# A change to a kernel

A Trainium2 kernel in raw Bass. Each change is traced through the code before it is run; then its result is given, and at the end why.

## The inputs

From the reference program:

~~~python
kernel_name = 'mk_conv_attn_hybrid_d2_conv_nchw96_8a6215'
~~~

The reference program's inputs, by name, type and shape:

~~~text
x: float32 [16, 96, 64, 64]
L0_conv_in_proj_w: float32 [384, 96]
L0_conv_conv2d_w: float32 [192, 1, 3, 3]
L0_conv_m_in_proj_w: float32 [384, 192]
L0_conv_m_conv1d_w: float32 [192, 1, 3]
L0_conv_m_conv1d_b: float32 [192]
L0_conv_m_x_proj_w: float32 [44, 192]
L0_conv_m_dt_proj_w: float32 [192, 12]
L0_conv_m_dt_proj_b: float32 [192]
L0_conv_m_A_log: float32 [192, 16]
L0_conv_m_D: float32 [192]
L0_conv_m_out_proj_w: float32 [192, 192]
L0_conv_out_proj_w: float32 [96, 192]
L1_attn_w1: float32 [192, 96]
L1_attn_bn1_gamma: float32 [192]
L1_attn_bn1_beta: float32 [192]
L1_attn_bn1_mean: float32 [192]
L1_attn_bn1_var: float32 [192]
L1_attn_r: float32 [192, 192]
L1_attn_i: float32 [192, 192]
L1_attn_rb: float32 [192]
L1_attn_ib: float32 [192]
L1_attn_w2: float32 [96, 192]
L1_attn_bn2_gamma: float32 [96]
L1_attn_bn2_beta: float32 [96]
L1_attn_bn2_mean: float32 [96]
L1_attn_bn2_var: float32 [96]
L1_ffn_W1: float32 [384, 96]
L1_ffn_b1: float32 [384]
L1_ffn_W2: float32 [96, 384]
L1_ffn_b2: float32 [96]
~~~

## The kernel

This version passes the check below. Parts that the changes do not touch are left out, as marked.

~~~python
import concourse.bass as bass
from concourse import mybir
from contextlib import ExitStack
F32 = mybir.dt.float32
F16 = mybir.dt.float16
F8 = mybir.dt.float8e5
ALU = mybir.AluOpType
ACT = mybir.ActivationFunctionType
B, C, H, W = 16, 96, 64, 64
L = H * W
DI = 2 * C
NS = 16
G = B // 2
TC = 512
NCH = L // TC
RUNS = G * NCH
# ... lines 17 to 19 left out
UN = 24
GN_EPS, LN_EPS, BN_EPS = 1e-5, 1e-5, 1e-5
class Steps:
    def __init__(self, sem, names):
        self.sem, self.names = sem, names.split()
    def after(self, run, name):
        return run * len(self.names) + (self.names.index(name) + 1)
def wait(eng, sem, value):
    if isinstance(value, int) and value <= 0:
        return
    eng.wait_ge(sem, value)
def stand_apart(eng, passed):
    eng.sem_inc(passed, 1)
def wait_step(eng, steps, run, name):
    wait(eng, steps.sem, steps.after(run, name))
def group_norm_stage(nc, x, group_mean, xn):
    CB = 512
    with ExitStack() as ctx:
        def sb(name, shape, dt=F32):
            return ctx.enter_context(nc.sbuf_tensor(name, shape, dt))
# ... lines 40 to 54 left out
        passed = ctx.enter_context(nc.semaphore("gn_passed"))
# ... lines 56 to 60 left out
        V = Steps(ctx.enter_context(nc.semaphore("gn_dve")), "stats mv gm dev vv rs norm")
# ... lines 62 to 71 left out
        def _(sp):
            sp.dma_start(gmat[:, :], group_mean).then_inc(s_const, 16)
            def load(g, b):
                wait_step(sp, V, g * 2 + (b - 2), "norm")
# ... lines 76 to 82 left out
        def _(dve):
            dve.wait_ge(s_zero, 2)
            def batch(g, b):
# ... lines 86 to 89 left out
                last.then_inc(V.sem, 1)
                wait_step(dve, V, r, "stats")
                stand_apart(dve, passed)
                nc.vector.bn_aggr(mv[:, b, :], stats[:, b, :, :]).then_inc(V.sem, 1)
                dve.wait_ge(pe_mean, r + 1)
                nc.vector.tensor_copy(gm[:, b, :], ps_m[:, 0:1]).then_inc(V.sem, 1)
                wait_step(dve, V, r, "gm")
                nc.vector.tensor_tensor(dev[:, b, :], mv[:, b, 0:1], gm[:, b, :], ALU.subtract).then_inc(V.sem, 1)
                wait_step(dve, V, r, "dev")
                nc.vector.scalar_tensor_tensor(vv[:, b, :], dev[:, b, :], dev[:, b, :], mv[:, b, 1:2],
                                               ALU.mult, ALU.add).then_inc(V.sem, 1)
                dve.wait_ge(act_sd, r + 1)
                nc.vector.reciprocal(rs[:, b, :], sd[:, b, :]).then_inc(V.sem, 1)
                wait_step(dve, V, r, "rs")
                wait(dve, s_store[b], g * (16 * NCH))
                nc.vector.tensor_scalar(padded[:, b, 1:H + 1, 1:W + 1],
                                        xg[:, b, :].rearrange("c (h w) -> c h w", h=H),
                                        gm[:, b, :], rs[:, b, :], ALU.subtract, ALU.mult).then_inc(V.sem, 1)
            pairs(dve, batch)
        @block.tensor
        def _(pe):
            pe.wait_ge(s_const, 16)
            def batch(g, b):
                r = g * 2 + b
                wait_step(pe, V, r, "mv")
                nc.tensor.matmul(ps_m[:, 0:1], gmat[:, :], mv[:, b, 0:1], start=True, stop=True).then_inc(pe_mean, 1)
                wait_step(pe, V, r, "vv")
# ... lines 117 to 119 left out
        def _(act):
            act.wait_ge(s_zero, 2)
            def batch(g, b):
# ... lines 123 to 125 left out
                wait_step(act, V, r, "norm")
# ... lines 127 to 129 left out
                       .then_inc(s_store[b], 16)
            pairs(act, batch)
            for b in range(2):
# ... lines 133 to 153 stand in the diff
        wmo = sb("wmo", [128, 6, 128])
        wout = sb("wout", [128, 3, C])
        xpw = sb("xpw", [128, 2, 64])
        dtw = sb("dtw", [128, 2, 128])
        cols = sb("cols", [128, 3, 6])
# ... lines 159 to 170 stand in the diff
        b_t = sb("b_t", [128, 2, 2, TC])
        c_t = sb("c_t", [128, 2, 2, TC])
# ... lines 173 to 183 stand in the diff
        p = sb("p", [128, NPR, 2, TC])
        ot = sb("ot", [C, 2, TC])
        ps_x = ctx.enter_context(nc.psum_tensor("ps_x", [128, 2, 2, TC], F32))
# ... lines 187 to 191 left out
        passed = sem("passed")
        with nc.Block() as block:
            @block.sync
            def _(sp):
                todo = [(win, "win"), (wgate, "wgate"), (wm, "wm"), (wmo, "wmo"), (wout, "wout"), (xpw, "xpw"),
# ... lines 197 to 202 left out
                sp.dma_start(taps[:, :, :], w["conv"].to_broadcast([C, 9, DI])).then_inc(s_w, 16)
                sp.wait_ge(s_w, 14 * 16)
            @block.vector
            def _(dve):
                dve.wait_ge(s_w, 14 * 16)
                for t in range(9):
                    nc.vector.tensor_tensor(taps[:, t, :], taps[:, t, :], win[:, :], ALU.mult)
                for n in range(3):
                    for k in range(3):
                        nc.vector.tensor_scalar(cdiag[:, n, k, :], ident[:, :], cols[:, n, k:k + 1], None, ALU.mult)
                nc.vector.memset(hst[:, :], 0.0)
                nc.vector.memset(xh[:, :, :], 0.0)
# ... lines 215 to 219 left out
                act.wait_ge(s_set, 1)
                nc.scalar.mul(av, av, -1.0).then_inc(s_set, 1)
        xin_in = [sem("xin_in_even"), sem("xin_in_odd")]
        bc_stored = sem("bc_stored")
        bc_in = sem("bc_in")
        dt_stored = sem("dt_stored")
        dt_in = [sem(f"dt_in{i}") for i in range(NDT)]
        dx_stored = sem("dx_stored")
        dx_in = [sem(f"dx_in{i}") for i in range(NDX)]
        u_pool = sem("u_pool")
        stored = sem("stored")
        x_ready = sem("x_ready")
        y_summed = sem("y_summed")
        da_ready = sem("da_ready")
        u_ready = sem("u_ready")
        h_ready = sem("h_ready")
        hst_kept = sem("hst_kept")
        y_out = sem("y_out")
        p_ready = sem("p_ready")
        yz_ready = sem("yz_ready")
# ... lines 240 to 251 stand in the diff
        def all_runs(eng, body):
            body(-2, 0, 0, 0, True, False, False, False)
# ... lines 254 to 264 left out
        with nc.Block() as block:
            @block.sync
            def _(sp):
# ... lines 268 to 286 stand in the diff
                        U = r * UN + s
                        if conv and s == 0:
# ... lines 289 to 337 stand in the diff
            @block.tensor
            def _(pe):
# ... lines 340 to 342 left out
                def conv_product(par, n):
# ... lines 344 to 349 left out
                    else:
                        out, weights = bank_b[64 * b:64 * b + 64], taps[:, tap, 128:DI]
# ... lines 352 to 364 left out
                def conv1d(out, n):
                    for k in range(3):
                        ins = mm(out, cdiag[:, n, k, :], xh[:, n, k:k + TC], k == 0, k == 2)
                    ins.then_inc(PE.sem, 1)
                def gate(out, par, tile):
# ... lines 370 to 372 left out
                    mm(out[0:64], wgate[:, 128:DI], win_[:, 0, 1:1 + ROWS, 1:1 + W], True, True)
                    return mm(out[64:128], wgate[:, 128:DI], win_[:, 1, 1:1 + ROWS, 1:1 + W], True, True)
                def body(r, par, t, k, conv, pre, S, post):
                    i1, q, nx = r + 1, r - 1, 1 - par
                    for s in range(UN):
# ... lines 378 to 395 stand in the diff
                                if tile == 1 and post:
                                    wait_step(pe, ACQ, q, "ot1")
                                if tile == 1 and pre:
# ... lines 399 to 405 stand in the diff
                            ins.then_inc(y_summed, 1)
                        if pre:
                            if s == 1:
                                wait_step(pe, AX, i1, "xa2")
                                mix01((bank_a, bank_b), wm[:, 0], xa, PE).then_inc(PE.sem, 1)
                            if s == 2:
                                wait_step(pe, AC, i1, "xm0")
                                mix2(bank_a, wm[:, 0], xa).then_inc(PE.sem, 1)
# ... lines 414 to 419 left out
                            if s == 5:
                                wait_step(pe, AC, i1 - 1, "gs2")
# ... lines 422 to 424 left out
                        if post and s == 6:
# ... lines 426 to 428 left out
                            else:
                                wait_step(pe, AC, RUNS - 1, "gs2")
                                wait_step(pe, ACQ, q - 1, "ot1")
                            mix01((bank_b, ps_y[:, nx, :]), wmo, zs[:, nx], PEQ).then_inc(PEQ.sem, 1)
                        if pre and s == 7:
# ... lines 434 to 437 left out
                            mm(bank_a[64:128], xpw[64:128, 1, :], xs[64:128, nx, 2, :], False, True).then_inc(PE.sem, 1)
                        if post and s == 7:
                            wait_step(pe, DVQ, q, "yg0")
                            mix2(bank_b, wmo, zs[:, nx]).then_inc(PEQ.sem, 1)
# ... lines 442 to 450 left out
                        if pre:
                            if s == 8:
                                if post:
                                    wait_step(pe, DVQ, q, "yg2")
                                wait_step(pe, AC, i1, "xp")
                                mm(bank_a, dtw[32:64, 0, :], xp[32:64, :], True, True).then_inc(PE.sem, 1)
                                mm(bank_b, dtw[96:128, 0, :], xp[96:128, :], True, True).then_inc(PE.sem, 1)
                            if s == 9:
                                wait_step(pe, AC, i1, "re0")
                                mm(bank_a[0:64], dtw[32:64, 1, 0:64], xp[32:64, :], True, True)
                                mm(bank_a[64:128], dtw[96:128, 1, 0:64], xp[96:128, :], True, True).then_inc(PE.sem, 1)
                            if s == 10:
                                wait_step(pe, AC, i1, "re2")
                                mix01((bank_b, bank_a), wm[:, 1], xa, PE).then_inc(PE.sem, 1)
                            if s == 12:
                                wait_step(pe, AC, i1, "zs0")
# ... lines 467 to 476 stand in the diff
                            if s == 14:
                                pe.wait_ge(xin_in[k], t * 16 + 16)
                            for n in range(CONV_AT[s - 14], CONV_AT[s - 13]):
                                if n == 0:
                                    wait_step(pe, AC, i1, "zs2")
                                if n == 9:
                                    wait_step(pe, AC, i1, "gs0")
                                if n == 18:
                                    wait_step(pe, AX, r + 2, "xa0")
                                conv_product(par, n)
# ... lines 487 to 493 stand in the diff
                      .then_inc(hst_kept, 1)
                def silu(out, in_, bias=0.0):
                    return nc.scalar.activation(out, in_, ACT.Silu, bias=bias)
                def body(r, par, t, k, conv, pre, S, post):
                    i1, q, nx = r + 1, r - 1, 1 - par
# ... lines 499 to 508 stand in the diff
                            if s >= 2:
                                keep_states(s - 2, par)
                            elif not (isinstance(r, int) and r == 0):
                                keep_states(UN + s - 2, 1 - par)
                        if pre:
                            if s == 0:
                                wait_step(act, PC, i1, "cv2")
                                wait_step(act, PE, i1 - 1, "z2")
                                silu(xa[:, 2, :], bank_b).then_inc(AX.sem, 1)
# ... lines 518 to 523 stand in the diff
                                    wait_step(act, AC, i1, "hist")
                                for n in ((0, 1), (2,))[s - 1]:
                                    wait_step(act, PE, i1, f"xm{n}")
                                    nc.scalar.activation(xh[:, n, 2:TC + 2], (bank_a, bank_b, bank_a)[n], ACT.Copy)\
                                      .then_inc(AC.sem, 1)
                            if s == 5:
                                if post:
                                    act.wait_ge(yz_ready, r * 3)
                                for n in T:
                                    wait_step(act, PE, i1, f"c{n}")
                                    silu(xs[:, nx, n, :], (bank_b, bank_a, ps_y[:, nx, :])[n], cols[:, n, 3:4])\
                                        .then_inc(AC.sem, 1)
                            if s == 7:
                                wait_step(act, PE, i1, "xp")
                                wait_step(act, PE, i1 - 1, "dt2")
                                wait(act, bc_stored, 32 * i1)
                                nc.scalar.activation(xp[:, :], bank_a, ACT.Copy).then_inc(AC.sem, 1)
                        if post and s in (8, 9):
                            n = s - 8
                            wait_step(act, PEQ, q, f"op{n}")
                            wait(act, stored, q * 16 + 16)
                            nc.scalar.activation(ot[:, n, :], ps_y[0:C, nx, :], ACT.Copy).then_inc(ACQ.sem, 1)
# ... lines 546 to 554 stand in the diff
                                    nc.scalar.activation(ab[:, n, :], src, ACT.Abs, bias=cols[:, n, 5:6])\
                                      .then_inc(AC.sem, 1)
                                    nc.scalar.activation(dt_[:, n, :], src, ACT.Relu, bias=cols[:, n, 5:6])\
                                      .then_inc(AC.sem, 1)
# ... lines 559 to 566 stand in the diff
                                for n in ZG_AT[s]:
                                    if n == 0:
# ... lines 569 to 572 left out
                                    silu((zs, gs)[n // 3][:, nx, n % 3, :],
                                         (bank_b, bank_a, bank_b, bank_a, ps_y[:, par, :], ps_y[:, par, :])[n])\
                                        .then_inc(AC.sem, 1)
                        if conv:
                            for n in range(2):
                                if s == XA_AT[n]:
                                    wait_step(act, PC, r + 2, f"cv{n}")
                                    wait_step(act, PE, i1, "z2")
                                    silu(xa[:, n, :], (bank_b, bank_a)[n]).then_inc(AX.sem, 1)
                        if (pre and (s in (0, 5) or s in ZG_AT)) or (conv and s in XA_AT):
# ... lines 583 to 585 left out
            def _(dve):
                def body(r, par, t, k, conv, pre, S, post):
                    i1, q, nx = r + 1, r - 1, 1 - par
                    for s in range(UN):
                        U = r * UN + s
                        if pre and s == 0:
                            at = keep_v[:, i1 // 2, i1 % 2, :] if isinstance(i1, int) else keep_v[:, t - 1 + k, 1 - k, :]
                            nc.vector.tensor_copy(keepcol[:, nx, :], at).then_inc(DV.sem, 1)
# ... lines 594 to 608 stand in the diff
                                  .then_inc(u_ready, 1)
                            wait(dve, da_ready, U + 1)
                            wait(dve, p_ready, U - (NH - 1))
                            wait(dve, hst_kept, U - (NH - 1))
                            for j in range(2):
                                if not by_pool(s):
                                    wait(dve, u_ready, 2 * done + (j + 1))
                                ins = nc.vector.tensor_tensor_scan(
# ... lines 617 to 623 stand in the diff
                                nc.vector.scalar_tensor_tensor(
                                    xs[:, pv, tile, :], xs[:, pv, tile, :], cols[:, tile, 4:5],
                                    ps_y[:, (3 * pv + tile) % 2, :], ALU.mult, ALU.add).then_inc(y_out, 1)
                        if post:
                            for n in {6: (0, 1), 7: (2,)}.get(s, ()):
                                wait_step(dve, PEQ, q, f"mo{n}")
# ... lines 630 to 649 stand in the diff
            def _(pool):
                def tt(out, a, b, op):
                    return nc.gpsimd.tensor_tensor(out, a, b, op)
                def body(r, par, t, k, conv, pre, S, post):
                    i1, q, nx = r + 1, r - 1, 1 - par
                    for s in range(UN):
# ... lines 656 to 688 stand in the diff
        sp.dma_start(tile, src).then_inc(sem, 16)
    return 16 * len(pairs)
# ... lines 691 to 703 left out
def spectrum_in_stage(nc, x, delta, w, spec):
    NJ = NF // NCH
    with ExitStack() as ctx:
        def sb(name, shape, dt=F32):
            return ctx.enter_context(nc.sbuf_tensor(name, shape, dt))
        def sem(name):
            return ctx.enter_context(nc.semaphore(name))
        def pb(name, shape):
            return ctx.enter_context(nc.psum_tensor(name, shape, F32))
# ... lines 713 to 732 left out
        passed = sem("b1_passed")
# ... lines 734 to 789 left out
        def _(dve):
# ... lines 791 to 793 left out
            nc.vector.tensor_tensor(bn[:, 0, :], bn[:, 0, :], bn[:, 3, :], ALU.mult).then_inc(s_set, 1)
            dve.wait_ge(s_set, 5)
            nc.vector.tensor_tensor(w1[0:C, :], w1[0:C, :], bn[0:C, 0, :], ALU.mult).then_inc(s_set, 1)
            nc.vector.tensor_tensor(bn[:, 2, :], bn[:, 2, :], bn[:, 0, :], ALU.mult).then_inc(s_set, 1)
            dve.wait_ge(s_set, 7)
            nc.vector.tensor_tensor(w1[C:C + 1, :], bn[C:C + 1, 1, :], bn[C:C + 1, 2, :], ALU.subtract).then_inc(s_set, 1)
# ... lines 800 to 859 left out
        def _(pe):
# ... lines 861 to 864 left out
            def step(g, i):
# ... lines 866 to 888 left out
                if at:
# ... lines 890 to 893 left out
                    for hf in range(2):
                        hidden = h0[:, k % 2, hf, :, :].rearrange("p a c -> p (a c)")
                        for par in range(2):
                            rows, cols = 64 * par, 64 * (par ^ hf)
# ... lines 898 to 901 left out
def spectrum_mix_stage(nc, spec, w, back):
# ... lines 903 to 905 left out
    with ExitStack() as ctx:
        def sb(name, shape, dt=F32):
            return ctx.enter_context(nc.sbuf_tensor(name, shape, dt))
        def sem(name):
            return ctx.enter_context(nc.semaphore(name))
        at = sb("b2_at", [128, 4, K8, N2])
        dt_ = sb("b2_dt", [128, 4, K8, N2])
# ... lines 913 to 916 left out
        U = sb("b2_u", [128, 3, N2])
# ... lines 918 to 1051 left out
def output_stage(nc, x, delta, back, w, out):
    NJ = NF // NCH
    with ExitStack() as ctx:
        def sb(name, shape, dt=F32):
            return ctx.enter_context(nc.sbuf_tensor(name, shape, dt))
        def sem(name):
            return ctx.enter_context(nc.semaphore(name))
        def pb(name, shape):
            return ctx.enter_context(nc.psum_tensor(name, shape, F32))
# ... lines 1061 to 1100 left out
        passed = sem("b3_passed")
# ... lines 1102 to 1143 left out
        def _(pool):
            nc.gpsimd.memset(eps[:, :], BN_EPS).then_inc(s_set, 1)
            def add(b, part):
# ... lines 1147 to 1152 left out
            def step(g, i):
# ... lines 1154 to 1161 left out
                late = chunk_behind(g, i, 8)
# ... lines 1163 to 1231 left out
        def _(dve):
# ... lines 1233 to 1240 left out
            nc.vector.tensor_tensor(bn[:, 0:1], bn[:, 0:1], bn[:, 3:4], ALU.mult).then_inc(s_setv, 1)
# ... lines 1242 to 1244 left out
            nc.vector.tensor_tensor(bn[:, 2:3], bn[:, 2:3], bn[:, 0:1], ALU.mult).then_inc(s_setv, 1)
            dve.wait_ge(s_setv, 5)
            nc.vector.tensor_tensor(bn[:, 1:2], bn[:, 1:2], bn[:, 2:3], ALU.subtract).then_inc(s_setv, 1)
            def cast_first_layer(at, tiles):
                if at:
                    c, k, r = at
                    for m in tiles:
                        wait(dve, up16, c * 3 + (m + 1))
                        wait(dve, cast8, c * 3 + (m - 2))
                        nc.vector.tensor_scalar(r16[:, m, :], y16[:, m, :], bf1[:, m:m + 1], 0.0,
                                                ALU.add, ALU.max).then_inc(relued, 1)
# ... lines 1256 to 1260 left out
            def step(g, i):
# ... lines 1262 to 1285 left out
                if at:
# ... lines 1287 to 1291 left out
                    nc.vector.tensor_tensor(by_n2(t1[:, k % 8, :]), of_chunk(xt[:, k // NCH, :], k % NCH),
                                            by_n2(ob[:, k % 2, :]), ALU.add).then_inc(summed, 1)
                at = chunk_behind(g, i, 7)
                if at:
# ... lines 1296 to 1298 left out
                    nc.vector.tensor_scalar(o16[:, k % 2, :], g16[:, :], bf2[:, :], None, ALU.add).then_inc(o_done, 1)
            chunk_steps(dve, step, 7)
        @block.tensor
        def _(pe):
# ... lines 1303 to 1314 left out
            def step(g, i):
# ... lines 1316 to 1351 left out
                if at:
# ... lines 1353 to 1355 left out
                    stand_apart(pe, passed)
# ... lines 1357 to 1360 left out
def build(nc, w, out):
    xn = nc.dram_tensor("xn_chunks", (RUNS, 2, C, HALO), F32, kind="Internal").ap()
    delta = nc.dram_tensor("delta_chunks", (RUNS, 2, C, TC), F32, kind="Internal").ap()
# ... lines 1364 to 1372 stand in the diff
    output_stage(nc, w["x"], delta, back, w, out)
def _constants(np):
# ... lines 1375 to 1379 left out
    c["ident"] = eye(128)
    keep = np.ones((128, RUNS))
    keep[:, ::NCH] = 0
    c["keep"] = keep
# ... lines 1384 to 1423 left out
def _layouts(np, a):
# ... lines 1425 to 1454 left out
    xp = np.zeros((128, 2, 64), f)
# ... lines 1456 to 1462 left out
    for row in (32, 96):
# ... lines 1464 to 1499 left out
~~~

## The check

Each version is built for the chip and then run in the instruction-level simulator with its race detector on. The run must end, and the outputs must be finite and agree with the reference within bounds. A version can fail by a data race, a semaphore race, a deadlock, NaN or inf, wrong values, a read of memory that it has not written, or a refusal by the build. The simulator fills memory that was never written with NaN and refuses most reads of bytes that still belong to an earlier tile.

## Change 1, to the kernel above

~~~diff
--- before.py
+++ after.py
@@ -133,21 +133,21 @@
                 act.wait_ge(s_store[b], G * NCH * 16)
 NH = 4
 NDT = 4
-NPR = 4
+NPR = 6
 AHEAD = 3
 NDX = 2
-UD, UP = 16, 8
+NDA = 3
+UD, UP = 18, 6
 def by_pool(s):
-    return s % 3 == 2
+    return s % 4 == 3
 def before(s):
-    return s - s // 3
+    return s - s // 4
 def scan_stage(nc, xn, w, dt_rows, dx_rows, bc_rows, delta):
     with ExitStack() as ctx:
         def sb(name, shape, dt=F32):
             return ctx.enter_context(nc.sbuf_tensor(name, shape, dt))
         def sem(name):
             return ctx.enter_context(nc.semaphore(name))
-        win = sb("win", [C, DI])
         taps = sb("taps", [C, 9, DI])
         wgate = sb("wgate", [C, DI])
         wm = sb("wm", [128, 2, 6, 128])
@@ -159,12 +159,11 @@
         a_neg = sb("a_neg", [128, 3 * NS])
         xsel = sb("xsel", [128, 4, 128])
         ysel = sb("ysel", [128, 4, 32])
-        ident = sb("ident", [128, 128])
         cdiag = sb("cdiag", [128, 3, 3, 128])
         keep = sb("keep", [128, RUNS])
         xin = sb("xin", [C, 2, 2, HALO])
         dt_ = sb("dt", [128, 3, TC])
-        dtx = sb("dtx", [128, 2, 3, TC])
+        dtx = sb("dtx", [128, 3, TC])
         xs = sb("xs", [128, 2, 3, TC])
         zs = sb("zs", [128, 2, 3, TC])
         gs = sb("gs", [128, 2, 3, TC])
@@ -173,11 +172,12 @@
         keepcol = sb("keepcol", [128, 2, 1])
         xa = sb("xa", [128, 3, TC])
         xh = sb("xh", [128, 3, TC + 2])
+        win, ident = xa[0:C, 0, 0:DI], xa[:, 1, 0:128]
         ab = sb("ab", [128, 3, TC])
         lg = sb("lg", [128, 3, TC])
         xp = sb("xp", [128, TC])
         hst = sb("hst", [128, 3 * NS])
-        da = sb("da", [128, 2, 2, TC])
+        da = sb("da", [128, NDA, 2, TC])
         h = sb("h", [128, NH, 2, TC])
         dtb = sb("dtb", [128, NDT, 2, TC])
         dxb = sb("dxb", [128, NDX, 2, TC])
@@ -240,12 +240,12 @@
         T = range(3)
         PE = Steps(sem("pe_pre"), "xm0 xm1 xm2 c0 c1 c2 xp dt0 dt1 dt2 z0 z1 z2 g0 g1 g2")
         AC = Steps(sem("act_pre"), "hist xm0 xm1 xm2 xs0 xs1 xs2 xp ab0 re0 ab1 re1 ab2 re2 "
-                                   "ex zs0 zs1 zs2 gs0 gs1 ln gs2")
+                                   "ex ln zs0 zs1 zs2 gs0 gs1 gs2")
         PC = Steps(sem("pe_conv"), "cv0 cv1 cv2")
         AX = Steps(sem("act_conv"), "xa0 xa1 xa2")
-        DV = Steps(sem("dve_pre"), "keep m d")
-        DX = Steps(sem("dve_dtx"), "x")
-        PO = Steps(sem("pool_pre"), "e l")
+        DV = Steps(sem("dve_pre"), "keep m")
+        DX = Steps(sem("dve_dtx"), "x0 x1 x2")
+        PO = Steps(sem("pool_pre"), "e0 e1 l0 d0 e2 l1 d1 l2 d2")
         PEQ = Steps(sem("pe_post"), "mo0 mo1 mo2 op0 op1")
         DVQ = Steps(sem("dve_post"), "yg0 yg1 yg2")
         ACQ = Steps(sem("act_post"), "ot0 ot1")
@@ -268,19 +268,25 @@
                 def load_dt(V, sv, pv):
                     tile, m = sv // 8, sv % 8
                     wait(sp, da_ready, V - (NDT - 1))
-                    for j in range(2):
-                        row = 32 * (2 * (m % 2) + j) + 8 * (m // 2)
-                        sp.dma_start(dtb[:, sv % NDT, j, :],
-                                     dt_rows[pv, tile, row:row + 8, :].unsqueeze(1).to_broadcast([8, NS, TC]))\
-                            .then_inc(dt_in[sv % NDT], 16)
+                    sp.dma_start(dtb[:, sv % NDT, :, :].rearrange("p j c -> p (j c)"), spread(dt_rows, pv, tile, m))\
+                      .then_inc(dt_in[sv % NDT], 16)
                 def load_dx(V, sv, pv):
-                    tile, m, slot = sv // 8, sv % 8, sv // 3 % NDX
-                    wait(sp, h_ready, V - 5)
-                    for j in range(2):
-                        row = 32 * (2 * (m % 2) + j) + 8 * (m // 2)
-                        sp.dma_start(dxb[:, slot, j, :],
-                                     dx_rows[pv, tile, row:row + 8, :].unsqueeze(1).to_broadcast([8, NS, TC]))\
-                            .then_inc(dx_in[slot], 16)
+                    tile, m, slot = sv // 8, sv % 8, sv // 4 % NDX
+                    wait(sp, h_ready, V - 7)
+                    stand_apart(sp, passed)
+                    wait(sp, dx_stored, (V - sv) * 2 + 16 * (tile + 1))
+                    stand_apart(sp, passed)
+                    sp.dma_start(dxb[:, slot, :, :].rearrange("p j c -> p (j c)"), spread(dx_rows, pv, tile, m))\
+                      .then_inc(dx_in[slot], 16)
+                def spread(rows, pv, tile, m):
+                    at = rows[pv, tile, 8 * (m // 2):8 * (m // 2) + 8, 2 * (m % 2):2 * (m % 2) + 2, :]
+                    return at.rearrange("r j c -> r (j c)").unsqueeze(1).to_broadcast([8, NS, 2 * TC])
+                def store_dt(i, pv, tile):
+                    wait_step(sp, PO, i, f"d{tile}")
+                    sp.dma_start(dt_rows[pv, tile].rearrange("r g c -> g r c"), dt_[:, tile, :]).then_inc(dt_stored, 16)
+                def store_dx(i, pv, tile):
+                    wait_step(sp, DX, i, f"x{tile}")
+                    sp.dma_start(dx_rows[pv, tile].rearrange("r g c -> g r c"), dtx[:, tile, :]).then_inc(dx_stored, 16)
                 def body(r, par, t, k, conv, pre, S, post):
                     i1, q = r + 1, r - 1
                     for s in range(UN):
@@ -289,49 +295,52 @@
                             wait_step(sp, PE, r, "g2")
                             sp.dma_start(xin[:, par, :, :], xin_v[t, k]).then_inc(xin_in[k], 16)
                         if S and s + AHEAD < UN:
+                            if s + AHEAD in (8, 16):
+                                wait(sp, dt_stored, r * 48 + (32 if s + AHEAD == 8 else 48))
+                                stand_apart(sp, passed)
                             load_dt(U + AHEAD, s + AHEAD, par)
                             if by_pool(s + AHEAD):
                                 load_dx(U + AHEAD, s + AHEAD, par)
+                        if S and s == 0:
+                            store_dx(r, par, 1)
+                        if S and s == 3:
+                            store_dt(r, par, 2)
+                        if S and s == 5:
+                            store_dx(r, par, 2)
                         if pre and s == 9:
                             wait_step(sp, AC, i1, "xp")
                             for b in range(2):
-                                sp.dma_start(bc_rows[1 - par, b], xp[64 * b:64 * b + 32, :]).then_inc(bc_stored, 16)
+                                sp.dma_start(bc_rows[1 - par, :, b, :], xp[64 * b:64 * b + 2 * NS, :]).then_inc(bc_stored, 16)
                         if pre and s == 12:
                             wait(sp, u_ready, 2 * UD * (i1 - 1))
                             stand_apart(sp, passed)
-                            wait(sp, u_pool, UP * (i1 - 1))
+                            wait(sp, u_pool, 2 * UP * (i1 - 1))
                             stand_apart(sp, passed)
                             wait(sp, p_ready, UN * (i1 - 1))
                             stand_apart(sp, passed)
                             wait(sp, bc_stored, 32 * i1 + 32)
                             stand_apart(sp, passed)
-                            for b in range(2):
-                                for at, row in ((b_t, 0), (c_t, NS)):
-                                    sp.dma_start(at[:, 1 - par, b, :],
-                                                 bc_rows[1 - par, b, row:row + NS, :].unsqueeze(0).to_broadcast([8, NS, TC]))\
-                                        .then_inc(bc_in, 16)
+                            for at, row in ((b_t, 0), (c_t, NS)):
+                                sp.dma_start(at[:, 1 - par, :, :].rearrange("p b c -> p (b c)"),
+                                             bc_rows[1 - par, row:row + NS, :, :].rearrange("n b c -> n (b c)")
+                                             .unsqueeze(0).to_broadcast([8, NS, 2 * TC])).then_inc(bc_in, 16)
                         if post and s == 11:
                             wait_step(sp, ACQ, q, "ot1")
                             if isinstance(q, int):
                                 sp.dma_start(delta_v[q // 2, q % 2], ot[:, :, :]).then_inc(stored, 16)
                             else:
                                 sp.dma_start(delta_v[t - 2 + (k + 1) // 2, 1 - k], ot[:, :, :]).then_inc(stored, 16)
-                        if pre and s == 18:
-                            wait_step(sp, DV, i1, "d")
-                            sp.dma_start(dt_rows[1 - par].rearrange("t p c -> p t c"), dt_[:, :, :]).then_inc(dt_stored, 16)
-                        if pre and s == 20:
-                            wait_step(sp, DX, i1, "x")
-                            sp.dma_start(dx_rows[1 - par].rearrange("t p c -> p t c"), dtx[:, 1 - par, :, :])\
-                              .then_inc(dx_stored, 16)
+                        if pre and s == 19:
+                            store_dt(i1, 1 - par, 0)
+                        if pre and s == 22:
+                            store_dx(i1, 1 - par, 0)
+                        if pre and s == 23:
+                            store_dt(i1, 1 - par, 1)
                         if pre and s + AHEAD >= UN:
                             if s + AHEAD == UN:
-                                wait(sp, dt_stored, 16 * i1 + 16)
+                                wait(sp, dt_stored, 48 * i1 + 16)
                                 stand_apart(sp, passed)
                             load_dt(U + AHEAD, s + AHEAD - UN, 1 - par)
-                            if by_pool(s + AHEAD - UN):
-                                wait(sp, dx_stored, 16 * i1 + 16)
-                                stand_apart(sp, passed)
-                                load_dx(U + AHEAD, s + AHEAD - UN, 1 - par)
                 sp.sem_inc(stored, 16)
                 all_runs(sp, body)
                 sp.wait_ge(stored, RUNS * 16 + 16)
@@ -378,18 +387,18 @@
                         U = r * UN + s
                         if S:
                             tile, m = s // 8, s % 8
-                            if s == 0:
-                                wait_step(pe, DX, r, "x")
+                            if s % 8 == 0:
+                                wait_step(pe, DX, r, f"x{tile}")
                             if not by_pool(s):
                                 wait(pe, h_ready, U - 1)
                                 for j in range(2):
                                     row = 32 * (2 * (m % 2) + j)
                                     ins = mm(ps_x[:, s % 2, j, :], xsel[row:row + 32, m // 2, :],
-                                             dtx[row:row + 32, par, tile, :], True, True)
+                                             dtx[row:row + 32, tile, :], True, True)
                                 ins.then_inc(x_ready, 1)
-                        if s % 2 == 0 and ((S and s >= 4) or (post and s < 4)):
-                            late = s < 4
-                            rr, pv, sv = (r - 1, 1 - par, s + UN - 4) if late else (r, par, s - 4)
+                        if s % 2 == 1 and ((S and s >= 5) or (post and s < 5)):
+                            late = s < 5
+                            rr, pv, sv = (r - 1, 1 - par, s + UN - 5) if late else (r, par, s - 5)
                             tile, quad = sv // 8, sv % 8 // 2
                             if quad == 0:
                                 wait(pe, y_out, rr * 3 + (tile - 1))
@@ -399,7 +408,7 @@
                                     wait_step(pe, AC, i1, "xs2")
                                 if tile == 2 and pre:
                                     wait_step(pe, AC, i1, "gs2")
-                            wait(pe, p_ready, U - 2)
+                            wait(pe, p_ready, U - 3)
                             for g in range(4):
                                 ins = mm(ps_y[32 * g:32 * g + 32, (3 * pv + tile) % 2, :], ysel[:, quad, :],
                                          p[:, (sv + g // 2) % NPR, g % 2, :], quad == 0, quad == 3)
@@ -467,10 +476,11 @@
                                 mix2(bank_b, wm[:, 1], xa).then_inc(PE.sem, 1)
                                 wait_step(pe, AC, i1, "zs1")
                                 gate(bank_a, nx, 0).then_inc(PE.sem, 1)
+                            if s == 13:
                                 if S:
                                     pe.wait_ge(y_out, r * 3 + 1)
                                 gate(ps_y[:, par, :], nx, 1).then_inc(PE.sem, 1)
-                            if s == 14:
+                            if s == 15:
                                 wait_step(pe, AC, i1, "gs1")
                                 gate(ps_y[:, par, :], nx, 2).then_inc(PE.sem, 1)
                         if conv and s >= 14:
@@ -487,7 +497,7 @@
                 all_runs(pe, body)
             @block.scalar
             def _(act):
-                ZG_AT = {11: (0, 1), 13: (2, 3, 4), 17: (5,)}
+                ZG_AT = {11: (0, 1), 13: (2, 3), 14: (4,), 17: (5,)}
                 XA_AT = (17, 20)
                 def keep_states(sv, pv):
                     nc.scalar.mul(hst[:, 2 * sv:2 * sv + 2], h[:, sv % NH, :, TC - 1], keepcol[:, 1 - pv, :])\
@@ -499,10 +509,10 @@
                     for s in range(UN):
                         U = r * UN + s
                         if S:
-                            wait(act, dt_in[s % NDT], (r * (UN // NDT) + s // NDT) * 32 + 32)
-                            wait(act, h_ready, U - 1)
+                            wait(act, dt_in[s % NDT], (r * (UN // NDT) + s // NDT) * 16 + 16)
+                            wait(act, h_ready, U - 1 if by_pool(s) else U - (NDA - 1))
                             for j in range(2):
-                                at = ps_x[:, s % 2, j, :] if by_pool(s) else da[:, s % 2, j, :]
+                                at = ps_x[:, s % 2, j, :] if by_pool(s) else da[:, s % NDA, j, :]
                                 ins = nc.scalar.activation(at, dtb[:, s % NDT, j, :], ACT.Exp,
                                                            scale=a_neg[:, 2 * s + j:2 * s + j + 1])
                             ins.then_inc(da_ready, 1)
@@ -518,6 +528,7 @@
                             if s in (1, 2):
                                 if s == 1:
                                     wait_step(act, DV, i1, "keep")
+                                    wait_step(act, PO, i1 - 1, "e2")
                                     wait_step(act, PE, i1 - 1, "c2")
                                     nc.scalar.mul(xh[:, :, 0:2], xh[:, :, TC:TC + 2], keepcol[:, nx, :])\
                                       .then_inc(AC.sem, 1)
@@ -546,9 +557,9 @@
                         if pre:
                             if s in (8, 9):
                                 if s == 8:
-                                    wait_step(act, PO, i1 - 1, "e")
-                                    wait(act, dt_stored, 16 * i1)
-                                    wait_step(act, DX, i1 - 1, "x")
+                                    wait_step(act, PO, i1 - 1, "d2")
+                                    wait(act, dt_stored, 48 * i1)
+                                    wait_step(act, DX, i1 - 1, "x2")
                                 for n in ((0, 1), (2,))[s - 8]:
                                     wait_step(act, PE, i1, f"dt{n}")
                                     src = (bank_a, bank_b, bank_a)[n]
@@ -559,8 +570,8 @@
                             if s == 9:
                                 wait_step(act, AC, i1, "ab2")
                                 nc.scalar.activation(ab[:, :, :], ab[:, :, :], ACT.Exp, scale=-1.0).then_inc(AC.sem, 1)
-                            if s == 14:
-                                wait_step(act, DV, i1 - 1, "d")
+                            if s == 11:
+                                wait_step(act, PO, i1 - 1, "d2")
                                 wait_step(act, AC, i1, "ex")
                                 nc.scalar.activation(lg[:, :, :], ab[:, :, :], ACT.Ln, bias=1.0).then_inc(AC.sem, 1)
                             if s in ZG_AT:
@@ -594,15 +605,15 @@
                         if S:
                             tile = s // 8
                             if s == 0:
-                                dve.wait_ge(bc_in, r * 64 + 64)
+                                dve.wait_ge(bc_in, r * 32 + 32)
                             b = tile if tile < 2 else s % 2
                             done = r * UD + before(s)
-                            px, slot = ps_x[:, s % 2, :, :], s // 3 % NDX
+                            px, slot = ps_x[:, s % 2, :, :], s // 4 % NDX
                             if by_pool(s):
                                 decay, bu = px, dxb[:, slot, :, :]
-                                wait(dve, u_pool, r * UP + (s // 3 + 1))
+                                wait(dve, u_pool, 2 * (r * UP + (s // 4 + 1)))
                             else:
-                                decay, bu = da[:, s % 2, :, :], px
+                                decay, bu = da[:, s % NDA, :, :], px
                                 wait(dve, x_ready, done + 1)
                             for j in range(0 if by_pool(s) else 2):
                                 nc.vector.tensor_tensor(bu[:, j, :], bu[:, j, :], b_t[:, par, b, :], ALU.mult)\
@@ -617,7 +628,7 @@
                                     h[:, s % NH, j, :], decay[:, j, :], bu[:, j, :],
                                     hst[:, 2 * s + j:2 * s + j + 1], ALU.mult, ALU.add)
                             ins.then_inc(h_ready, 1)
-                        for tile, at, mine in ((0, 10, S), (1, 18, S), (2, 2, post)):
+                        for tile, at, mine in ((0, 11, S), (1, 19, S), (2, 3, post)):
                             if s == at and mine:
                                 rr, pv = (r, par) if tile < 2 else (r - 1, 1 - par)
                                 wait(dve, y_summed, rr * (UN // 2) + 4 * (tile + 1))
@@ -630,20 +641,16 @@
                                 nc.vector.tensor_tensor(gs[:, nx, n, :], (bank_b, ps_y[:, nx, :], bank_b)[n], gs[:, nx, n, :],
                                                         ALU.mult).then_inc(DVQ.sem, 1)
                         if pre:
-                            if s == 11:
-                                wait(dve, u_ready, 2 * UD * (i1 - 1))
-                                wait(dve, dx_stored, 16 * (i1 - 1))
+                            if s == 10:
                                 wait_step(dve, AC, i1, "ex")
-                                nc.vector.tensor_scalar(dtx[:, nx, :, :], ab[:, :, :], 1.0, 1.0, ALU.add, ALU.subtract)\
+                                nc.vector.tensor_scalar(xh[:, :, 0:TC], ab[:, :, :], 1.0, 1.0, ALU.add, ALU.subtract)\
                                   .then_inc(DV.sem, 1)
-                            if s == 17:
-                                wait_step(dve, PO, i1, "l")
-                                nc.vector.tensor_tensor(dt_[:, :, :], dt_[:, :, :], lg[:, :, :], ALU.add)\
-                                  .then_inc(DV.sem, 1)
-                            if s == 18:
-                                wait_step(dve, DV, i1, "d")
-                                nc.vector.tensor_tensor(dtx[:, nx, :, :], dt_[:, :, :], xs[:, nx, :, :], ALU.mult)\
-                                  .then_inc(DX.sem, 1)
+                        for tile, at, mine, i, pv in ((0, 17, pre, i1, nx), (1, 22, pre, i1, nx), (2, 1, S, r, par)):
+                            if s == at and mine:
+                                wait_step(dve, PO, i, f"d{tile}")
+                                wait(dve, dx_stored, (i - 1) * 48 + 16 * (tile + 1))
+                                nc.vector.tensor_tensor(dtx[:, tile, :], dt_[:, tile, :], xs[:, pv, tile, :],
+                                                        ALU.mult).then_inc(DX.sem, 1)
                 keep_v = keep[:, :].rearrange("p (t k o) -> p t k o", k=2, o=1)
                 all_runs(dve, body)
             @block.gpsimd
@@ -656,33 +663,38 @@
                         U = r * UN + s
                         if S:
                             if s == 0:
-                                pool.wait_ge(bc_in, r * 64 + 64)
-                            if by_pool(s + 2):
-                                v = s + 2
-                                slot, b = v // 3 % NDX, v // 8 if v < 16 else v % 2
-                                wait(pool, dx_in[slot], (r * (UP // NDX) + v // 3 // NDX) * 32 + 32)
-                                tt(dxb[:, slot, :, :], dxb[:, slot, :, :],
-                                   b_t[:, par, b:b + 1, :].to_broadcast([128, 2, TC]), ALU.mult).then_inc(u_pool, 1)
+                                pool.wait_ge(bc_in, r * 32 + 32)
+                            for j in range(2):
+                                if by_pool(s + 3 - j):
+                                    v = s + 3 - j
+                                    slot, b = v // 4 % NDX, v // 8 if v < 16 else v % 2
+                                    if j == 0:
+                                        wait(pool, dx_in[slot], (r * (UP // NDX) + v // 8) * 16 + 16)
+                                    tt(dxb[:, slot, j, :], dxb[:, slot, j, :], b_t[:, par, b, :], ALU.mult)\
+                                        .then_inc(u_pool, 1)
                             wait(pool, h_ready, U + 1)
-                            wait(pool, y_summed, r * (UN // 2) + (s // 2 - 1))
+                            wait(pool, y_summed, r * (UN // 2) + (s // 2 - (NPR // 2 - 1)))
                             b = s // 8 if s < 16 else s % 2
                             tt(p[:, s % NPR, :, :], h[:, s % NH, :, :],
                                c_t[:, par, b:b + 1, :].to_broadcast([128, 2, TC]), ALU.mult).then_inc(p_ready, 1)
-                        for tile, at, mine in ((0, 10, S), (1, 18, S), (2, 2, post)):
+                        for tile, at, mine in ((0, 11, S), (1, 2, post), (2, 3, post)):
                             if s == at and mine:
-                                rr, pv = (r, par) if tile < 2 else (r - 1, 1 - par)
+                                rr, pv = (r, par) if tile < 1 else (r - 1, 1 - par)
                                 wait(pool, y_out, rr * 3 + (tile + 1))
                                 wait_step(pool, AC, rr, f"zs{tile}")
                                 tt(zs[:, pv, tile, :], xs[:, pv, tile, :], zs[:, pv, tile, :], ALU.mult)\
                                     .then_inc(yz_ready, 1)
                         if pre:
-                            if s == 12:
+                            for tile in {10: (0,), 14: (1,), 18: (2,)}.get(s, ()):
                                 wait_step(pool, DV, i1, "m")
-                                tt(dtx[:, nx, :, :], ab[:, :, :], dtx[:, nx, :, :], ALU.subtract).then_inc(PO.sem, 1)
-                            if s == 15:
                                 wait_step(pool, AC, i1, "ln")
-                                wait_step(pool, PO, i1, "e")
-                                tt(lg[:, :, :], lg[:, :, :], dtx[:, nx, :, :], ALU.add).then_inc(PO.sem, 1)
+                                tt(ab[:, tile, :], ab[:, tile, :], xh[:, tile, 0:TC], ALU.subtract).then_inc(PO.sem, 1)
+                            for tile in {14: (0,), 18: (1,), 22: (2,)}.get(s, ()):
+                                wait_step(pool, PO, i1, f"e{tile}")
+                                tt(lg[:, tile, :], lg[:, tile, :], ab[:, tile, :], ALU.add).then_inc(PO.sem, 1)
+                            for tile in {15: (0,), 19: (1,), 23: (2,)}.get(s, ()):
+                                wait_step(pool, PO, i1, f"l{tile}")
+                                tt(dt_[:, tile, :], dt_[:, tile, :], lg[:, tile, :], ALU.add).then_inc(PO.sem, 1)
                 all_runs(pool, body)
 def load_consts(sp, sem, pairs):
     for tile, src in pairs:
@@ -1364,9 +1376,9 @@
     spec = nc.dram_tensor("spectrum", (G, 2, 32, NF, 2, DI), F32, kind="Internal").ap()
     back = nc.dram_tensor("spectrum_back", (G, 2, NF, 32, 2, DI), F32, kind="Internal").ap()
     group_norm_stage(nc, w["x"], w["group_mean"], xn)
-    dt_rows = nc.dram_tensor("dt_rows", (2, 3, 128, TC), F32, kind="Internal").ap()
-    dx_rows = nc.dram_tensor("dx_rows", (2, 3, 128, TC), F32, kind="Internal").ap()
-    bc_rows = nc.dram_tensor("bc_rows", (2, 2, 2 * NS, TC), F32, kind="Internal").ap()
+    dt_rows = nc.dram_tensor("dt_rows", (2, 3, 32, 4, TC), F32, kind="Internal").ap()
+    dx_rows = nc.dram_tensor("dx_rows", (2, 3, 32, 4, TC), F32, kind="Internal").ap()
+    bc_rows = nc.dram_tensor("bc_rows", (2, 2 * NS, 2, TC), F32, kind="Internal").ap()
     scan_stage(nc, xn, w, dt_rows, dx_rows, bc_rows, delta)
     spectrum_in_stage(nc, w["x"], delta, w, spec)
     spectrum_mix_stage(nc, spec, w, back)
~~~

### Trace

1. Hunks in order.
- Constants: NPR 6, NDA 3, UD/UP 18/6, `by_pool` at s%4==3. `win`, `ident` become views of `xa`; `dtx` loses its parity dim; `da` has 3 slots, `p` 6.
- Steps: `ln` follows `ex`; DV has 2 names, DX 3, PO 9.
- SP: one DMA per `load_dt`/`load_dx`; per-tile `store_dt`/`store_dx` on `dt_stored`/`dx_stored`; merged `bc` loads.
- PE: x per tile, y sums on odd s, gates at 12/13/15.
- ACT: `ZG_AT`, da slots, waits on PO/DX.
- DVE: y at 11/19/3, `m` into `xh`, dtx per tile.
- Pool: u in halves, yz at 11/2/3, e/l/d per tile.
- Build: DRAM row layouts.

2. Space, in bytes per partition. HALO is left out; 10*66=660 is taken from the window shapes.
- Weights and constants from `taps` to `keep`: 27272. `xin` 10560 gives 37832.
- `dt`, `dtx` 12288: 50120. `xs`, `zs`, `gs` 36864: 86984. `b_t`, `c_t` 16384: 103368. `keepcol` 8, `xa` 6144, `xh` 6168: 115688. `ab`, `lg` 12288: 127976. `xp` 2048, `hst` 192: 130216.
- `da` 12288, `h` 16384, `dtb` 16384, `dxb` 8192: 183464. `p` 24576, `ot` 4096: 212136.
- The limit is about 212,800 (about 208 KiB), so it fits by about 700 under that HALO.

3. Are `win` and `ident` overwritten too early? They are read in the set-up block (`taps ... ALU.mult`, `cdiag`). `xa` is first written at `silu(xa[:, n, :]...)` in the later block, at s=17 of run -2. The ranges, columns 0:192 of slot 0 and 0:128 of slot 1, are disjoint. Closed, as far as printed lines go.

4. Step orders.
- ACT emits ex (s=9), ln (11), zs0, zs1, zs2, gs0 (13), gs1 (14), gs2 (17): the AC list.
- Pool emits e0 (10), e1 l0 (14), d0 (15), e2 l1 (18), d1 (19), l2 (22), d2 (23): the PO list.
- PE emits z2, g0 at 12, g1 at 13, g2 at 15; ACT needs g1 at 14 and g2 at 17. No cycle. Pool at s=10 waits for ln at ACT s=11, which needs `h_ready` U-1, scans through s=9. The orders agree.

5. Slot rings.
- da: ACT at s rewrites the slot of s-3 and waits `U - (NDA - 1)`=U-2, so scan U-3 is done. A pool step writes `ps_x[s%2]` and waits U-1, so scan U-2 is done.
- p: `s // 2 - 2` sums cover pair s//2-3, the slot's last reader; for s=6 that is one sum. PE at s reads p of s-5 and s-4, count U-3, as written. For s=1 late: (r-1)*24+22=U-3.
- dxb: sv-8 used the slot, and `V - 7` covers its scan. `dx_in` for v=3, 11, 19 needs 16, 32, 48: v//8 gives 0, 1, 2. `u_pool` gains two per step and the scan waits 2*(...). These counts hold.

6. PSUM banks. Tile 0 lies in `ps_y[par]`, summed at s=5..11, y at 11; g1 enters at 13 after `y_out` r*3+1. Tile 2 reuses the bank at 21 after gs2. Tile 1 lies in `ps_y[nx]` after ot1. Not all of the waits for c2 at s=5 are printed. The printed lines order these three tiles' uses of the banks.

7. Is `xh` safe as home of m? m writes columns 0:TC and leaves the two history columns. It waits on ex, and ACT reached ex after waiting for c0..c2, so the conv1d reads are over. The next `hist` waits for PO e2 of i1-1, which follows Pool's reads. Closed by `wait_step(act, PO, i1 - 1, "e2")`.

8. Layout. A row is 32*(2*(m%2)+j)+8*(m//2); stored as r=8*(m//2).., g=2*(m%2)+j it matches `spread`. The slice merges j and c since j steps TC. bc gives [16, 1024] per load, and `bc_in` counts two DMAs, 32 per run. Legal and consistent.

9. Reuse of `dtx`. Tile 0 for i1 is written at s=17, after scans through 17 have waited on `x_ready`, so PE's reads of tile 0 are over. Tile 1 at s=22 and tile 2 at the next s=1 follow likewise. The remaining guard is `wait(dve, dx_stored, (i - 1) * 48 + 16 * (tile + 1))`, which rests on what a partial count proves.

10. `dt_stored`, run 0. d0 is stored at s=19 of run -1. SP waits `48 * i1 + 16`=16 at s=21, before issuing d1 at s=23, so d0 is sound. d2 is issued at run 0, s=3. The wait for tile 1 is `wait(sp, dt_stored, ... 32 ...)` at s=5, **after** d2's issue. Does anything make d1 complete before d2 starts? SP between s=23 and s=3 waits on PO d1, PE g2, `da_ready`, `dx_stored` 16, DX x1 and PO d2. None waits `dt_stored` 32. So d1 and d2 can both be in flight on one semaphore.

11. What the count then means. The Trainium skill's DMA page says each DMA runs on up to 16 engines that finish independently, completion is not FIFO per issuing engine, and with two DMAs in flight on one semaphore a threshold can pass before the first has landed. With d0's 16 in, 32 can be met by, say, 10 of d1 and 6 of d2. Being on one SP queue does not close this. For run r the numbers are 48r+32; r=1 gives 80, with d1 and d2 spanning 64 to 96.

12. `dx_stored`. SP at s=0 waits 48r+16 inside `load_dx` for sv=3, before `store_dx(r, par, 1)`, so x0 is sound. x1 is issued at s=0 and x2 at s=5. The first wait for 48r+32 is `load_dx` for sv=11 at s=8. The sv=7 load at s=4 waits only 48r+16. So x1 and x2 share the count as well, and DVE at s=22 leans on 48r+32 for rewriting `dtx` tile 1. For r=0, threshold 32 lies between 16 and 48 with both open.

13. Does the surrounding code show that such sharing is harmless? `dt_in` and `dx_in` keep one semaphore per slot, each with at most one load pending; `bc_stored` and `bc_in` wait for whole sums. None of those waits stops part way through two open DMAs.

14. Weighing. Counts, rings, banks and orders close. The fault met first is the wait on `dt_stored` for 32 at SP s=5 of run 0, reachable by increments of d1 or d2; next is `dx_stored` at s=8. On ordinary timing d1 has likely landed, as it was issued several steps earlier, so values may come out right; a detector that judges by order would still see the ambiguous wait. The forecast is a semaphore race, with some chance of a pass if same-queue DMA increments are treated as ordered.

Verdict before the run: it fails with a semaphore race (chance of passing: 36 in 100).

### Result

The version failed with a data race.

~~~text
RaceCondition: Single-core race (core 0)
READ(h) without proper synchronization with prior op WRITE(h) which is DVE instruction #252, but this READ is only synchronized with DVE instructions through #249.
Prior Instruction I-4503 : DVE TensorScalarPtr wait:S[u_ready]>=1 out=[dt.float32@h_set:[[4096, 128], [1, 512]]] in=[dt.float32@da_set:[[3072, 128], [1, 512]], dt.float32@hst_set:[[48, 128], [1, 1]], dt.float32@ps_x_set:[[2048, 128], [1, 512]]] op0=AluOpType.mult reverse0=False op1=AluOpType.add reverse1=False apply_transpose=False is_tensor_scalar_addr=False is_scalar_tensor_tensor=True is_tensor_tensor_scan=True negate_second_output=False 
Current Instruction I-3094 : ACT Activation out=[dt.float32@hst_set:[[48, 128], [1, 2]]] in=[dt.float32@h_set+511:[[4096, 128], [512, 2]], 0, dt.float32@keepcol_set+1:[[2, 128], [1, 1]], 0] func=ActivationFunctionType.Identity  update:S[hst_kept]++1
~~~

## Trying a fix

ACT reads `h` slot 0, last column of both halves, into `hst` columns 0:2: that is `keep_states(0, 0)` at run 0, s=2. The unordered write is DVE #252, the first half of scan 0; ACT is synchronized only through #249. The line at fault is `wait(act, h_ready, U - 1 if by_pool(s) else U - (NDA - 1))`. It asks for U-2, here 0, which `wait` skips, whereas `keep_states(s - 2, par)` needs U-1. The old wait covered `da` and `h` together. The repair can supply U-1 after the Exp and before either `keep_states`, preserving the third `da` slot. Separately, steps 10 to 12 remain open: `d2` and `x2` are issued before their predecessors' counts are waited for. `store_dt` and `store_dx` can wait first.

~~~diff
--- before.py
+++ after.py
@@ -283,7 +283,11 @@
                     return at.rearrange("r j c -> r (j c)").unsqueeze(1).to_broadcast([8, NS, 2 * TC])
                 def store_dt(i, pv, tile):
+                    wait(sp, dt_stored, i * 48 + 16 * tile)
+                    stand_apart(sp, passed)
                     wait_step(sp, PO, i, f"d{tile}")
                     sp.dma_start(dt_rows[pv, tile].rearrange("r g c -> g r c"), dt_[:, tile, :]).then_inc(dt_stored, 16)
                 def store_dx(i, pv, tile):
+                    wait(sp, dx_stored, i * 48 + 16 * tile)
+                    stand_apart(sp, passed)
                     wait_step(sp, DX, i, f"x{tile}")
                     sp.dma_start(dx_rows[pv, tile].rearrange("r g c -> g r c"), dtx[:, tile, :]).then_inc(dx_stored, 16)
@@ -517,4 +521,5 @@
                                                            scale=a_neg[:, 2 * s + j:2 * s + j + 1])
                             ins.then_inc(da_ready, 1)
+                            wait(act, h_ready, U - 1)
                             if s >= 2:
                                 keep_states(s - 2, par)
~~~

U-1 completes scan U-2 before its state is read, while Exp still needs only U-2 for non-pool steps. That scan depends on earlier ACT work, so no cycle arises. Each store now follows all 48i+16*tile earlier increments, making later uncounted increments ordered after counted ones, including for DVE's waits on `dx_stored`. The new waits need only DMAs already issued and use no space. A fault in left-out PSUM waits remains possible; a pass is likelier. Chance of passing: 76 in 100.

The patched version passed the check.

The run confirms that ordering the state read behind its scan removes the reported race; the patched version was not run on a chip. It cures the fault. The store waits, untested alone, order `d2` behind `d1` and `x2` behind `x1`; waits already in SP's loads kept the other successive stores apart. "The new waits need only DMAs already issued" holds for the store waits only: `wait(act, h_ready, U - 1)` needs a DVE scan. Restoring U-1 ahead of Exp would forfeit the third `da` slot.

## Why change 1 failed

The code decides this: a reader of `h` must wait for the scan that wrote it, and `h_ready` rises once per scan. Before the change, the U-1 wait on every ACT step protected the untouched `keep_states` as well.

A chip is exposed too (not run): the Trainium skill's architecture page says engines run in parallel and unsynchronised access is a real hazard. A stale last column would seed the next chunk's `hst`.

The trace in hindsight. Step 5 is incomplete. It tested the new wait only for the `da` slot: "waits `U - (NDA - 1)`=U-2, so scan U-3 is done". That sentence is true, but it assumed that freeing the slot was the old wait's only duty. `keep_states(s - 2, par)` stands unchanged just after the lines this hunk changes, and its read of `h` is printed. Step 14's "Counts, rings, banks and orders close" is therefore false.

Steps 10 to 12 recount correctly: the later store was ordered neither after the wait nor after the increments that the wait counted. The first run stopped on another fault, so whether the checker objects to this sharing is not shown. The patched version removes it, as each store waits for the ones before it on the same semaphore. Step 14 was wrong to rank it as the fault met first.

To carry over. When a change lowers the value of a wait, list every later access that relied on the old value, on that engine or on one that waits for its increments, unchanged lines included, and recount each against the waits that remain.
